# A change to a kernel

A Trainium2 kernel in raw Bass. Each change is traced through the code before it is run; then its result is given, and at the end why.

## The inputs

From the reference program:

~~~python
kernel_name = 'mk_conv_seq_d2_conv_nchw256_44d5bb'
~~~

The reference program's inputs, by name, type and shape:

~~~text
x: float32 [4, 256, 64, 64]
L0_conv_wq: float32 [32, 256]
L0_conv_bq: float32 [32]
L0_conv_wk: float32 [32, 256]
L0_conv_bk: float32 [32]
L0_conv_wv: float32 [256, 256]
L0_conv_bv: float32 [256]
L0_conv_gamma: float32 [1]
L1_conv_norm_g: float32 [256]
L1_conv_norm_b: float32 [256]
L1_conv_in_w: float32 [772, 256]
L1_conv_conv_w: float32 [512, 4]
L1_conv_conv_b: float32 [512]
L1_conv_dt_bias: float32 [4]
L1_conv_A_log: float32 [4]
L1_conv_Dp: float32 [4]
L1_conv_rms_w: float32 [256]
L1_conv_out_w: float32 [256, 256]
L1_conv_se1_w: float32 [64, 256]
L1_conv_se1_b: float32 [64]
L1_conv_se2_w: float32 [256, 64]
L1_conv_se2_b: float32 [256]
~~~

## The kernel

This version passes the check below. Parts that the changes do not touch are left out, as marked.

~~~python
from contextlib import ExitStack
import concourse.bass as bass
from concourse import mybir
ALU = mybir.AluOpType
ACT = mybir.ActivationFunctionType
AX = mybir.AxisListType
F32 = mybir.dt.float32
F16 = mybir.dt.float16
I32 = mybir.dt.int32
P = 128
B, C, N = 4, 256, 4096
CH = C // P
D = C // 8
BLK = 512
NB = N // BLK
G = B * NB
HALF = BLK // 2
HB = N // HALF
# ... lines 19 to 22 left out
QT = BLK // P
KT = N // P
NST, HD, NH = 128, 64, 4
CONVD = C + 2 * NST
CM = CONVD // P
TAPS = 4
HALO = TAPS - 1
TH = QT * NH
RING = 4
P32S = 3
QS = 3
PSHIFT = 14 * 0.6931471805599453
MROW = 256.0
STK = 3 * D
VW = C + 2
EXPMASK = 0x7F800000
# ... lines 39 to 48 stand in the diff
K_Y = (4, 8, 12, 17)
K_SUM = (6, 10, 14, 19)
K_SQ = (8, 12, 16, 21)
K_XT = (13, 30)
K_XB = 4
K_RMS = 22
K_YN = (27, 28)
K_LN = 1
K_BN = 20
ATANH = (0.24393908557512392, 0.21398560403658082, 0.28620207414998045, 0.39998711246772783, 0.666666790264323, 2.0)
AHEAD = 10
PAIRS = STEPS // 2
K_PARTS_FIRST, K_MR_FIRST, K_QR_FIRST = PAIRS, PAIRS + 1, PAIRS + 2
K_PARTS, K_MR, K_QR = STEPS - AHEAD, STEPS - AHEAD + 2, STEPS - AHEAD + 3
T_PROJ, D_PROJ = 36, 24
# ... lines 64 to 75 left out
        return None
    b, t = (s - MIX_SLOT) // NB, (s - MIX_SLOT) % NB * SLOT + K - T_MIX
    return (b, t // D_MIX) if b < B - 1 and t >= 0 and t % D_MIX == 0 and t // D_MIX < NB else None
def stat_at(s, K):
    b = s // NB + 1
    return (b, K // 4) if s % NB == 0 and b < B and K % 4 == 2 else None
def gate_at(s):
    return (s - MIX_SLOT) // NB if s >= MIX_SLOT and (s - MIX_SLOT) % NB == 0 else None
def fills_at(s, K):
    out = []
    A, Bk, O = s - 1, s - 2, s - 3
    if K == K_OUT and 0 <= O < G:
        out += [("out", O, 0), ("out", O, 1)]
    if 0 <= A < G:
        if K == K_X1T:
# ... lines 91 to 105 stand in the diff
    if 0 <= Bk < G:
        for c in range(QT):
            if K == K_CB[c]:
                out += [("cb", Bk, c)]
            if K == K_Y[c]:
                out += [("y", Bk, c), ("st", Bk, c)]
        if K == K_YT:
            out += [("yT", Bk, 0), ("yT", Bk, 1)]
    if s < G:
        for r in range(2):
            if K == K_XT[r]:
                out += [("xT", 2 * s + r, 0)]
        if not s and K < 2 * NB - V_FIRST:
            out += [("v", *divmod(V_FIRST + K, 2))]
        if K == (K_MR if s else K_MR_FIRST) or K == STEPS + K_MR and 2 * s + 2 < NHALF:
# ... lines 121 to 155 left out
def conv_attention_mamba_kernel(nc, x, wqkT, bqk, wvT, wv, gamma, inT, wqk, conv_w, conv_b,
                                dt_bias, A_log, Dp, outT, se1T, se1_b, se2T, columns, out):
    ctx = ExitStack()
    with ctx:
        def sb(name, shape, dt=F32):
            return ctx.enter_context(nc.sbuf_tensor(name, shape, dt))
        def ps(name, shape=(P, 512)):
            return ctx.enter_context(nc.psum_tensor(name, list(shape), F32))
        def sem(name):
            return ctx.enter_context(nc.semaphore(name))
        def dram(name, shape, dt=F32):
            return nc.dram_tensor(name, shape, dt, kind="Internal").ap()
        v_hi = sb("v_hi", [P, KT, VW], F16)
        v_lo = sb("v_lo", [P, KT, C], F16)
        kst = [sb(f"kst{r}", [STK + 2, N], F16) for r in range(2)]
        qs = [sb(f"qs{r}", [STK + 2, HALF], F16) for r in range(QS)]
        p32 = sb("p32", [P, P32S, BLK])
        p_hi = sb("p_hi", [P, RING, BLK], F16)
        p_lo = sb("p_lo", [P, RING, BLK], F16)
        maxes = sb("maxes", [P, 2, 2, NB // 2])
        mcol = sb("mcol", [P, 2, 2])
# ... lines 177 to 183 stand in the diff
        cols = sb("cols", [P, 5, CH])
        gcol, bcol, rmscol, bvcol, s2col = (cols[:, k, :] for k in range(5))
        se1b = sb("se1b", [C // 4, 1])
        cw = sb("cw", [P, CM, TAPS])
        cb = sb("cb", [P, CM])
        bqk_sb = sb("bqk_sb", [2 * D, 1])
        gam = sb("gam", [P, 1])
        gbv = sb("gbv", [P, CH])
        dtb = sb("dtb", [P, NH])
        alog = sb("alog", [P, NH])
        arow = sb("arow", [P, NH])
        dcol = sb("dcol", [P, NH])
        ident = sb("ident", [P, P])
        ident4 = sb("ident4", [P, NH, P])
        identh = sb("identh", [P, P], F16)
        zrow = sb("zrow", [TH, P])
        wmax = sb("wmax", [P, 5])
        wmaxa = sb("wmaxa", [P, 5])
        xmax = sb("xmax", [P, NB])
        xmaxa = sb("xmaxa", [P, NB])
        scs = sb("scs", [P, 2, 8])
        sci = sb("sci", [P, 8], I32)
        qkscale = sb("qkscale", [2 * D, 2])
        work = sb("work", [P, 16 * BLK])
        x0 = work[:, :].rearrange("p (h n) -> p h n", h=CH)
        x1 = work[:, 0:1024].rearrange("p (t c) -> p t c", t=QT)
        u = work[:, 1024:2048].rearrange("p (t c) -> p t c", t=QT)
# ... lines 211 to 218 stand in the diff
        qkf = sb("qkf", [2 * D, BLK])
        qk_hi = sb("qk_hi", [2 * D, BLK], F16)
        qk_lo = sb("qk_lo", [2 * D, BLK], F16)
        xr = sb("xr", [P, CH, BLK])
        xT = sb("xT", [P, 2, 2, C])
        x1c = sb("x1c", [P, CH, BLK])
        og = sb("og", [P, CH, BLK])
        mix_x = sb("mix_x", [P, CH, BLK])
        mix_o = sb("mix_o", [P, CH, BLK])
        rden = sb("rden", [P, 2, 2])
        bst = sb("bst", [P, QT, 6])
        mv = sb("mv", [P, QT, 2])
        nw = sb("nw", [P, 5, QT])
        nwi = nw[:, :, :].bitcast(I32)
# ... lines 233 to 238 left out
        dtt = sb("dtt", [P, 8, TH])
        dt16 = sb("dt16", [P, 2, TH])
        dA16 = sb("dA16", [P, TH])
        cum16 = sb("cum16", [P, TH])
        dAr = sb("dAr", [TH, P])
        cumr = sb("cumr", [TH, P])
        totb = sb("totb", [P, TH])
        lt = sb("lt", [P, NH, P])
        mt = sb("mt", [P, NH, P])
        xsB = sb("xsB", [P, QT, C + NST])
# ... lines 249 to 251 left out
        S = sb("S", [P, C])
        Sd = sb("Sd", [P, C])
        yt = sb("yt", [P, 2, 2, C])
# ... lines 255 to 276 left out
        p_cv = ps("p_cv")
        rows_d = dram("rows_d", (G, TH * P))
        tot_d = dram("tot_d", (G, TH))
# ... lines 280 to 317 left out
        q_ready = sem("q_ready")
        et_ready = sem("et_ready")
        exp_done = sem("exp_done")
        hi_done = sem("hi_done")
        lo_dve = sem("lo_dve")
        lo_pool = sem("lo_pool")
        pv_done = sem("pv_done")
        xb_ready = sem("xb_ready")
        xT_done = sem("xT_done")
        x1_done = sem("x1_done")
        filled = sem("filled")
        ln_guess = sem("ln_guess")
        ln_ready = sem("ln_ready")
        u_done = sem("u_done")
# ... lines 332 to 338 stand in the diff
        dt_ready = sem("dt_ready")
        dA_done = sem("dA_done")
        dAr_done = sem("dAr_done")
        cum_ready = sem("cum_ready")
        rows_ready = sem("rows_ready")
        cum16_done = sem("cum16_done")
        rows_stored = sem("rows_stored")
        rows_loaded = sem("rows_loaded")
        xbc_filled = sem("xbc_filled")
        tap_done = sem("tap_done")
        halo_done = sem("halo_done")
        conv_done = sem("conv_done")
        tanh_done = sem("tanh_done")
        silu_done = sem("silu_done")
        ztanh_done = sem("ztanh_done")
        zs_done = sem("zs_done")
        xsB_done = sem("xsB_done")
# ... lines 356 to 363 left out
        y_ready = sem("y_ready")
# ... lines 365 to 375 left out
        gate_ready = sem("gate_ready")
        mix_loaded = sem("mix_loaded")
        mix_done = sem("mix_done")
        out_stored = sem("out_stored")
        last_loaded = [sem(f"last_loaded{j}") for j in range(NB)]
        xv = x.rearrange("b (h p) n -> b p h n", p=P)
        ov = out.rearrange("b (h p) n -> b p h n", p=P)
        w_first = [(wnat[:, 0:2 * C].rearrange("p (h n) -> p h n", h=2), wv.rearrange("(h p) n -> p h n", p=P)),
                   (wnat[0:D, 2 * C:3 * C], wqk[0:D, :]),
                   (wnat[0:D, 3 * C:4 * C], wqk[D:2 * D, :]),
                   (wmax[0:D, 3:4], bqk[0:D].rearrange("(p a) -> p a", a=1)),
                   (wmax[0:D, 4:5], bqk[D:2 * D].rearrange("(p a) -> p a", a=1)),
                   (wqkT_sb[:, :, :], wqkT.rearrange("(h p) n -> p h n", p=P)),
                   (wvT_sb[:, :, :], wvT.rearrange("(h p) n -> p h n", p=P)),
# ... lines 390 to 396 stand in the diff
                   (cw[:, :, :], conv_w.rearrange("(m p) k -> p m k", p=P)),
                   (cb[:, :], conv_b),
                   (se1b[:, :], se1_b.rearrange("(p a) -> p a", a=1)),
                   (dtb[:, :], dt_bias.partition_broadcast(P)),
                   (alog[:, :], A_log.partition_broadcast(P)),
                   (dcol[:, :], Dp.partition_broadcast(P))]
        block = ctx.enter_context(nc.Block())
        qk_bank = [pl[0][:, :], pl[1][:, :], p_et[:, :], p_cv[:, :], p_mx[:, 0, :], p_mx[:, 1, :], acc[:, 0, :],
                   acc[:, 1, :]]
        def emptied(key):
# ... lines 407 to 414 stand in the diff
                "se2": (gate_raw, g + 1),
            }[name]
        def bank(key):
            return pl[PLACE[key] % 2]
        def n_filled(key):
            return PLACE[key] + 1
        def wait(e, semaphore, value):
            if value > 0:
                e.wait_ge(semaphore, value)
        def pool_lows(n):
            h, k = divmod(n, STEPS)
            return h * len(POOL_LOW) + sum(1 for q in POOL_LOW if q <= k)
        def by_pool(n):
            return n % STEPS in POOL_LOW
# ... lines 429 to 441 left out
        def _(e):
            def load_xr(s):
                wait(e, filled, n_filled(("xT", 2 * s - 1, 0)) if s else 0)
                e.dma_start(xr[:, :, :], xv[s // NB, :, :, s % NB * BLK:(s % NB + 1) * BLK]).then_inc(xr_loaded, 16)
            def load_xin(b, j, q):
                before = q - 2
                if before >= 0:
# ... lines 449 to 451 left out
                    else:
                        e.wait_ge(filled, n_filled(("v", pb * NB + r - NB, 1)))
# ... lines 454 to 538 left out
            for s in range(SLOTS):
                b = s // NB + 1
                for K in range(SLOT):
# ... lines 542 to 546 left out
                    if s == G and K == K_X1T + 2:
                        load_last()
                    if K == K_OUT + 1 and 0 <= s - 3 < G - LAST:
                        e.wait_ge(og_done, 2 * (s - 3) + 2)
                        e.dma_start(og_d[s - 3], og[:, :, :]).then_inc(og_stored, 16)
                    if K == K_X1T + 1 and 0 <= s - 1 < G - 1:
                        e.wait_ge(x1c_done, 2 * (s - 1) + 2)
                        e.dma_start(x1_d[s - 1], x1c[:, :, :]).then_inc(x1_stored, 16)
                    if K == K_CUM and 0 <= s - 1 < G:
# ... lines 556 to 583 left out
        def _(e):
# ... lines 585 to 594 left out
            for h in range(NH):
# ... lines 596 to 613 left out
            def sources(g, c):
                n = g * QT + c
                e.wait_ge(xsB_done, n + 1)
                e.wait_ge(dt_ready, g + 1)
                wait(e, filled, n_filled(("y", (n - 2) // QT, (n - 2) % QT)) if n >= 2 else 0)
                wait(e, xw_ready, n - 1)
                e.tensor_tensor(xsd[:, c % 2, :].rearrange("p (h d) -> p h d", h=NH),
                                xsB[:, c, 0:C].rearrange("p (h d) -> p h d", h=NH),
                                dt16[:, g % 2, c * NH:(c + 1) * NH].unsqueeze(2).to_broadcast([P, NH, HD]),
                                ALU.mult).then_inc(xsd_ready, 1)
                wait(e, yt_ready, n - 1)
                e.tensor_tensor(xd[:, c % 2, :].rearrange("p (h d) -> p h d", h=NH),
                                xsB[:, c, 0:C].rearrange("p (h d) -> p h d", h=NH),
                                dcol[:, :].unsqueeze(2).to_broadcast([P, NH, HD]), ALU.mult).then_inc(xd_ready, 1)
            def decays(g, c):
# ... lines 629 to 631 left out
                wait(e, filled, n_filled(("st", (n - 1) // QT, (n - 1) % QT)) if n else 0)
                e.tensor_tensor(xw[:, :].rearrange("p (h d) -> p h d", h=NH),
                                xsd[:, c % 2, :].rearrange("p (h d) -> p h d", h=NH),
                                lt[:, :, P - 1:P].to_broadcast([P, NH, HD]), ALU.mult).then_inc(xw_ready, 1)
# ... lines 636 to 639 left out
                e.tensor_tensor(Sd[:, :].rearrange("p (h d) -> p h d", h=NH),
                                S[:, :].rearrange("p (h d) -> p h d", h=NH),
                                totb[:, c * NH:(c + 1) * NH].unsqueeze(2).to_broadcast([P, NH, HD]),
                                ALU.mult).then_inc(Sd_ready, 1)
            def newton(w):
                for _ in range(3):
# ... lines 646 to 649 left out
                    e.tensor_scalar(w[:, 1, :], w[:, 1, :], -0.5, 1.5, ALU.mult, ALU.add)
# ... lines 651 to 662 left out
            def softplus(g, part):
                if part == 0:
                    if g == 0:
                        e.wait_ge(cols_ready, 1)
                    e.wait_ge(dtz_ready, g + 1)
                    e.tensor_tensor(dtt[:, 5, :], dtt[:, 4, :], dtt[:, 4, :], ALU.mult)
                    e.drain()
                    e.tensor_scalar(dtt[:, 6, :], dtt[:, 5, :], ATANH[0], None, ALU.mult)
                if part in (1, 2):
                    for a in ATANH[1:3] if part == 1 else ATANH[3:5]:
                        e.drain()
                        e.tensor_scalar(dtt[:, 6, :], dtt[:, 6, :], a, None, ALU.add)
                        e.drain()
                        e.tensor_tensor(dtt[:, 6, :], dtt[:, 6, :], dtt[:, 5, :], ALU.mult)
                if part == 3:
                    e.drain()
                    e.tensor_scalar(dtt[:, 6, :], dtt[:, 6, :], ATANH[5], None, ALU.add)
                    e.drain()
                    e.tensor_tensor(dtt[:, 6, :], dtt[:, 6, :], dtt[:, 4, :], ALU.mult)
                    e.drain()
                    e.tensor_tensor(dt16[:, g % 2, :], dtt[:, 6, :], dtt[:, 3, :], ALU.add)
                    e.drain()
                    wait(e, dA_done, g)
                    e.tensor_tensor(dtt[:, 7, :].rearrange("p (t h) -> p t h", h=NH),
                                    dt16[:, g % 2, :].rearrange("p (t h) -> p t h", h=NH),
                                    arow[:, :].unsqueeze(1).to_broadcast([P, QT, NH]), ALU.mult).then_inc(dt_ready, 1)
            def outputs(g, c):
                n = g * QT + c
                e.wait_ge(yt_ready, n + 1)
# ... lines 692 to 700 stand in the diff
                if 0 <= s - 1 < G and K == K_LN + 2:
                    norm(s - 1)
                g = s - 2
                if 0 <= g < G:
                    if K == K_RMS + 1:
                        root_mean(g)
                    for c in range(QT):
                        if K == K_SRC[c]:
                            sources(g, c)
                        if K == K_CB[c]:
                            decays(g, c)
                        if K == K_SUM[c]:
                            outputs(g, c)
                if 0 <= s - 1 < G and K_DT + 3 <= K < K_DT + 7:
                    softplus(s - 1, K - K_DT - 3)
# ... lines 716 to 725 left out
        def _(e):
# ... lines 727 to 731 left out
            def v_high(b, j, t):
                n = 2 * (b * NB + j) + t
                key = ("v", b * NB + j, t)
                e.wait_ge(filled, n_filled(key))
# ... lines 736 to 741 left out
                e.activation(dst, bank(key)[:, :].rearrange("p (n c) -> p n c", n=2), ACT.Copy,
                             scale=scs[:, b % 2, 0:1]).then_inc(v_hi_done, 1)
# ... lines 744 to 761 left out
            def x_tokens(h):
                key = ("xT", h, 0)
                e.wait_ge(filled, n_filled(key))
                wait(e, x1_done, (h - 1) * 2)
                e.activation(xT[:, h % 2], bank(key)[:, :].rearrange("p (t c) -> p t c", t=2),
                             ACT.Copy).then_inc(xT_done, 1)
            def stage_a(g, K):
                if K == K_X1T:
# ... lines 770 to 776 left out
                    for h in range(CH):
                        key = ("x1T", g, h)
                        e.wait_ge(filled, n_filled(key))
                        wait(e, x1_stored, g * 16)
                        e.activation(x1c[:, h, :], bank(key)[:, :], ACT.Copy).then_inc(x1c_done, 1)
                for r in range(2):
                    if K == K_U[r]:
                        e.wait_ge(ln_ready, g + 1)
                        wait(e, filled, n_filled(("uT", g - 1, 1)) if g else 0)
                        for t in (2 * r, 2 * r + 1):
                            ins = e.activation(u[:, t, :], x1[:, t, :], ACT.Identity, bias=nw[:, 4, t:t + 1],
                                               scale=nw[:, 3, t:t + 1])
                        ins.then_inc(u_done, 1)
                if K == K_UT:
# ... lines 791 to 797 stand in the diff
                    e.wait_ge(dtabs_ready, g + 1)
                    e.activation(dtt[:, 2, :], dtt[:, 1, :], ACT.Exp, scale=-1.0).then_inc(dtexp_done, 1)
                if K == K_DAT - 2:
                    e.wait_ge(dt_ready, g + 1)
                    wait(e, filled, n_filled(("dAT", g - 1, 0)) if g else 0)
                    e.activation(dA16[:, :], dtt[:, 7, :], ACT.Exp).then_inc(dA_done, 1)
                for m in range(CM):
                    if K == K_XBC[m]:
                        e.wait_ge(xbc_filled, g * CM + m + 1)
                        e.wait_ge(halo_done, g + 1)
                        e.activation(xbc[:, m, HALO:HALO + BLK], p_cv[:, :], ACT.Copy)
                        e.activation(p_cv[:, :], p_cv[:, :], ACT.Identity, bias=cb[:, m:m + 1],
                                     scale=cw[:, m, HALO:TAPS]).then_inc(tap_done, 1)
                    if K == K_XBC[m] + 3:
                        n = g * CM + m
# ... lines 813 to 825 stand in the diff
                        e.wait_ge(filled, n_filled(key))
                        wait(e, filled, n_filled(("st", g - 1, QT - 1)) if g else 0)
                        wait(e, xd_ready, g * QT)
                        e.activation(xsB[:, c, :], bank(key)[:, 0:C + NST], ACT.Copy).then_inc(xsB_done, 1)
            def stage_b(g, K):
                for c in range(QT):
                    if K == K_SQ[c]:
                        n = g * QT + c
                        e.wait_ge(y_ready, n + 1)
                        wait(e, rms_ready, g)
                        wait(e, sq_done, n)
                        e.activation(sq[:, :], y[:, c, :], ACT.Square, accum_out=ms[:, c:c + 1]).then_inc(sq_done, 1)
                for r in range(2):
                    if K == K_YN[r]:
                        e.wait_ge(rms_ready, g + 1)
                        for t in (2 * r, 2 * r + 1):
                            ins = e.activation(y[:, t, :], y[:, t, :], ACT.Copy, scale=rw[:, 3, t:t + 1])
                        ins.then_inc(yn_done, 1)
                if K == K_YT:
                    for h in range(CH):
                        key = ("yT", g, h)
                        e.wait_ge(filled, n_filled(key))
                        wait(e, filled, n_filled(("out", g - 1, 1)) if g else 0)
                        e.activation(yT[:, h, :], bank(key)[:, :], ACT.Copy, scale=rmscol[:, h:h + 1])\
                            .then_inc(yT_done, 1)
            def stage_out(g):
                b, i = divmod(g, NB)
                for h in range(CH):
                    key = ("out", g, h)
                    e.wait_ge(filled, n_filled(key))
# ... lines 856 to 861 left out
                    e.activation(dst[:, h, :], bank(key)[:, :], ACT.Copy,
                                 accum_out=pacc[:, b % 2, h, i:i + 1]).then_inc(og_done, 1)
            def gates(b, K):
                if K == 4:
                    key = ("se1", b, 0)
                    e.wait_ge(filled, n_filled(key))
                    e.activation(hdn[:, :], bank(key)[0:C // 4, 0:1], ACT.Relu, bias=se1b[:, :],
                                 scale=1.0 / N).then_inc(hdn_ready, 1)
                if K == 7:
                    key = ("se2", b, 0)
                    e.wait_ge(filled, n_filled(key))
                    wait(e, mix_done, b * NB)
                    for h in range(CH):
                        ins = e.activation(gate[:, h:h + 1], bank(key)[:, h:h + 1], ACT.Identity,
# ... lines 876 to 878 left out
                    e.activation(gate[:, :], gate[:, :], ACT.Tanh, scale=0.5).then_inc(gate_th, 1)
            def step(s, K):
# ... lines 881 to 884 left out
                if K == K_OUT and 0 <= s - 3 < G:
# ... lines 886 to 906 left out
            for j in range(NB):
                e.wait_ge(qk_filled, j + 1)
                wait(e, qk_split, j - 1)
                e.activation(th[0:2 * D, j % 2, :], qk_bank[j][0:2 * D], ACT.Identity, bias=scs[0:2 * D, 1, 0:1],
                             scale=qkscale[:, 0:1]).then_inc(qkf_done, 1)
# ... lines 912 to 922 left out
        def _(e):
            e.wait_ge(w_loaded, 16 * len(w_first))
            def begin(key):
                n = PLACE[key]
                if n >= 2:
                    e.wait_ge(*emptied(FILLS[n - 2]))
                return pl[n % 2]
            def x_slice(b, j):
                return x0[:, :, j * BLK:(j + 1) * BLK] if b == 0 else xin[(2 * NB * (b - 1) + NB + j) % 2][:, :, :]
            def qk(b, j):
# ... lines 933 to 935 left out
                else:
                    o = begin(("qk", b * NB + j, 0))
                    e.wait_ge(xin_loaded[j % 2], (NB * (b - 1) + NB // 2 + j // 2 + 1) * 16)
                xs = x_slice(b, j)
                for h in range(CH):
                    mm = e.matmul(o[0:2 * D, :], wqkT_sb[:, h, :], xs[:, h, :], start=(h == 0), stop=(h == CH - 1))
                mm.then_inc(filled if b else qk_filled, 1)
            def values_of(b, j, t):
                o = begin(("v", b * NB + j, t))
                xs = x_slice(b, j)
                for k in range(2):
                    tok = (2 * t + k) * P
                    for h in range(CH):
                        mm = e.matmul(o[:, k * C:(k + 1) * C], xs[:, h, tok:tok + P],
                                      wvT_sb[:, h, :], start=(h == 0), stop=(h == CH - 1))
                mm.then_inc(filled, 1)
            def max_pair(h, n):
# ... lines 953 to 960 left out
                for r in range(2):
                    kb = 2 * pair + r
                    mm = e.matmul(p_mx[:, r, :], qs[h % QS][0:STK, t * P:(t + 1) * P],
                                  kst[h // HB % 2][0:STK, kb * BLK:(kb + 1) * BLK], start=True, stop=True)
                mm.then_inc(mx_ready, 1)
            def max_rows(h):
                o = begin(("mr", h, 0))
                e.wait_ge(m_ready, h + 1)
                for t in range(2):
                    mm = e.matmul(o[STK:STK + 2, t * P:(t + 1) * P], mparts[:, h % 2, t, :], identh[:, :],
                                  start=True, stop=True)
                mm.then_inc(filled, 1)
            def energies(n):
# ... lines 974 to 979 left out
                for kk in range(2):
                    tile = 2 * k + kk
                    mm = e.matmul(p_et[:, kk * HALF:(kk + 1) * HALF], kst[h // HB % 2][:, tile * P:(tile + 1) * P],
                                  qs[h % QS][:, :], start=True, stop=True)
                mm.then_inc(et_ready, 1)
            def values(n):
# ... lines 986 to 1003 left out
                for t in range(2):
                    for kk in range(2):
                        at = kk * HALF + t * P
                        mm = e.matmul(acc[:, t, 0:C + 1], p_lo[:, r, at:at + P], v_hi[:, 2 * k + kk, 0:C + 1],
                                      start=False, stop=(k == STEPS - 1 and kk == 1))
                mm.then_inc(pv_done, 1)
            def turn(key, src, h):
                o = begin(key)
                for t in range(QT):
                    mm = e.transpose(o[:, t * P:(t + 1) * P], src[:, t, h * P:(h + 1) * P], ident[:, :])
                mm.then_inc(filled, 1)
            def fill(key):
# ... lines 1016 to 1018 left out
                elif name == "v":
                    values_of(*divmod(g, NB), i)
                elif name == "mr":
                    max_rows(g)
                elif name == "xT":
                    o = begin(key)
                    e.wait_ge(xb_ready, (g // 2 + 1) * CH)
                    for t in range(2):
                        for h in range(CH):
                            tok = (g % 2 * 2 + t) * P
                            mm = e.transpose(o[:, t * C + h * P:t * C + (h + 1) * P], xr[:, h, tok:tok + P],
                                             ident[:, :])
                    mm.then_inc(filled, 1)
                elif name == "x1T":
                    e.wait_ge(x1_done, 4 * g + 4)
                    turn(key, x1, i)
# ... lines 1035 to 1054 stand in the diff
                    e.wait_ge(dA_done, g + 1)
                    e.transpose(o[0:TH, 0:P], dA16[:, :], ident[:, :]).then_inc(filled, 1)
                elif name == "cumT":
                    o = begin(key)
                    e.wait_ge(cum_ready, g + 1)
                    e.transpose(o[:, 0:TH], cumr[:, :], ident[0:TH, 0:TH]).then_inc(filled, 1)
                elif name == "xsB":
                    o = begin(key)
                    e.wait_ge(silu_done, g * CM + 3)
                    for m in range(CM - 1):
                        mm = e.transpose(o[:, m * P:(m + 1) * P], xc[:, m, i * P:(i + 1) * P], ident[:, :])
                    mm.then_inc(filled, 1)
                elif name == "cb":
                    o = begin(key)
                    e.wait_ge(silu_done, (g + 1) * CM)
                    e.matmul(o[:, 0:P], xc[:, 2, i * P:(i + 1) * P], xc[:, 3, i * P:(i + 1) * P],
                             start=True, stop=True).then_inc(filled, 1)
                elif name == "y":
                    n = g * QT + i
                    o = begin(key)
# ... lines 1075 to 1079 left out
                    for h in range(NH):
                        mm = e.matmul(o[:, h * HD:(h + 1) * HD], mt[:, h, :], xsd[:, i % 2, h * HD:(h + 1) * HD],
                                      start=True, stop=True)
                    mm.then_inc(filled, 1)
                elif name == "st":
                    o = begin(key)
                    e.wait_ge(xw_ready, g * QT + i + 1)
                    e.matmul(o[:, 0:C], xsB[:, i, C:C + NST], xw[:, :], start=True, stop=True).then_inc(filled, 1)
                elif name == "yT":
                    e.wait_ge(yn_done, 2 * g + 2)
                    turn(key, y, i)
                elif name == "out":
                    e.wait_ge(yT_done, 2 * g + 2)
                    o = begin(key)
                    for h in range(CH):
                        mm = e.matmul(o[:, :], outT_sb[:, h, i * P:(i + 1) * P], yT[:, h, :],
                                      start=(h == 0), stop=(h == CH - 1))
                    mm.then_inc(filled, 1)
                elif name == "se1":
                    o = begin(key)
                    e.wait_ge(pooled_ready, g + 1)
                    for h in range(CH):
                        mm = e.matmul(o[0:C // 4, 0:1], se1T_sb[:, h, :], pools[:, h:h + 1],
                                      start=(h == 0), stop=(h == CH - 1))
                    mm.then_inc(filled, 1)
                elif name == "se2":
                    o = begin(key)
                    e.wait_ge(hdn_ready, g + 1)
                    for h in range(CH):
                        mm = e.matmul(o[:, h:h + 1], se2T_sb[:, h * P:(h + 1) * P], hdn[:, :], start=True, stop=True)
                    mm.then_inc(filled, 1)
# ... lines 1111 to 1117 stand in the diff
                n = s * SLOT + K
                if s < G:
                    energies(n + 3)
                    for of in pairs_at(*divmod(n, STEPS)):
                        max_pair(*of)
                if s == 1 and K == 0:
                    e.wait_ge(w2_loaded, 16 * len(w_later))
                for key in fills_at(s, K):
                    fill(key)
                if 0 <= s - 1 < G:
                    for m in range(CM):
                        if K == K_XBC[m]:
                            convolve(s - 1, m)
                if s < G:
# ... lines 1132 to 1152 left out
        def _(e):
# ... lines 1154 to 1187 left out
            def scales(b):
# ... lines 1189 to 1196 left out
                v.tensor_tensor(sc[:, 3:5], sc[:, 3:5], wmaxa[:, 3:5], ALU.add)
# ... lines 1198 to 1200 left out
                v.tensor_scalar(sc[:, 0:1].bitcast(I32), sci[:, 2:3], -1.0, float((2 * 127 + 14) << 23),
                                ALU.mult, ALU.add)
                v.tensor_tensor(sci[:, 5:6], sci[:, 4:5], sci[:, 3:4], ALU.subtract)
                e.drain()
                v.tensor_scalar(sci[:, 6:7], sci[:, 5:6], 0.5, float(ONEBITS), ALU.mult, ALU.add)
# ... lines 1206 to 1210 left out
                v.tensor_scalar(qkscale[D:2 * D, r:r + 1].bitcast(I32), sci[D:2 * D, 7:8], -1.0, float(2 * ONEBITS),
                                ALU.mult, ALU.add)
                v.reciprocal(sc[:, 6:7], sc[:, 0:1])
# ... lines 1214 to 1218 left out
            def qk_split_of(b, j):
                n = b * NB + j
                key = ("qk", n, 0)
                e.wait_ge(filled, n_filled(key))
                v.tensor_scalar(qkf[:, :], bank(key)[0:2 * D, :], bqk_sb[:, :], qkscale[:, b % 2:b % 2 + 1],
                                ALU.add, ALU.mult).then_inc(qkf_done, 1)
# ... lines 1225 to 1229 left out
            def v_low(b, j, t):
# ... lines 1231 to 1238 left out
                v.scalar_tensor_tensor(lo, bank(("v", b * NB + j, t))[:, :].rearrange("p (n c) -> p n c", n=2),
# ... lines 1240 to 1244 left out
            def max_parts(h):
# ... lines 1246 to 1249 left out
                v.tensor_scalar(mcol[:, 1, :], mcol[:, 0, :], -PSHIFT, 1.0 / MROW, ALU.add, ALU.mult)
                e.drain()
                wait(e, filled, n_filled(("mr", h - 2, 0)) if h >= 2 else 0)
# ... lines 1253 to 1256 left out
            def query_rows(h):
                key = ("mr", h, 0)
                e.wait_ge(filled, n_filled(key))
                v.tensor_copy(qs[h % QS][STK:STK + 2, :], bank(key)[STK:STK + 2, 0:HALF]).then_inc(q_ready, 1)
# ... lines 1261 to 1267 left out
            def attended(h):
                if not h:
                    e.wait_ge(filled, n_filled(("v", NB - 1, 1)))
                g, r = divmod(h, 2)
                e.wait_ge(pv_done, (h + 1) * STEPS)
                v.reciprocal(rden[:, 0, :], acc[:, :, C:C + 1].rearrange("p t a -> p (t a)"))
                e.wait_ge(xT_done, h + 1)
                if g and r == 0:
                    e.wait_ge(u_done, 2 * g)
                    e.wait_ge(filled, n_filled(("x1T", g - 1, 1)))
# ... lines 1278 to 1280 left out
                for t in range(2):
                    v.scalar_tensor_tensor(x1[:, 2 * r + t, :], acc[:, t, 0:C], rden[:, 1, t:t + 1], xT[:, r, t, :],
                                           ALU.mult, ALU.add).then_inc(x1_done, 1)
# ... lines 1284 to 1287 left out
            def rsqrt_guess(w, wi, src, scale, eps):
                v.tensor_scalar(w[:, 0, :], src, scale, eps, ALU.mult, ALU.add)
                e.drain()
                v.tensor_scalar(wi[:, 1, :], wi[:, 0, :], 1, None, ALU.logical_shift_right)
                e.drain()
                return v.tensor_scalar(wi[:, 3, :], wi[:, 1, :], -1.0, float(0x5F3759DF), ALU.mult, ALU.add)
            def stage_a(g, K):
                if K == 1:
                    bn(1)
                    e.drain()
                    wait(e, ln_ready, g)
                    for t in range(QT):
                        v.bn_aggr(mv[:, t, :], bst[:, t, :])
                if K == K_LN:
# ... lines 1302 to 1325 stand in the diff
                            e.wait_ge(tap_done, g * CM + m + 1)
                        for j in ((2, 1) if K == K_XBC[m] + 1 else (0,)):
                            e.drain()
                            ins = v.scalar_tensor_tensor(p_cv[:, :], xbc[:, m, j:j + BLK], cw[:, m, j:j + 1],
                                                         p_cv[:, :], ALU.mult, ALU.add)
                        if K == K_XBC[m] + 2:
                            ins.then_inc(conv_done, 1)
                    if K == K_XBC[m] + 3:
                        e.wait_ge(tanh_done, g * CM + m + 1)
                        if g:
                            e.wait_ge(filled, n_filled(("xsB", g - 1, QT - 1) if m < 2 else
                                                       ("cb", g - 1, QT - 1) if m == 2 else ("y", g - 1, QT - 1)))
                        v.scalar_tensor_tensor(xc[:, m, :], th[:, m % 2, :], 1.0, p_cv[:, :], ALU.add, ALU.mult)\
                            .then_inc(silu_done, 1)
                if K == K_XBC[CM - 1] + 4:
                    e.drain()
                    if (g + 1) % NB:
# ... lines 1343 to 1355 stand in the diff
                    wait(e, rows_stored, g * 32)
                    v.tensor_copy(dAr[:, :], bank(key)[0:TH, 0:P]).then_inc(dAr_done, 1)
                    e.drain()
                    wait(e, filled, n_filled(("cumT", g - 1, 0)) if g else 0)
                    v.tensor_tensor_scan(cumr[:, :], dAr[:, :], zrow[:, :], 1.0, ALU.mult, ALU.add)\
                        .then_inc(cum_ready, 1)
                    e.drain()
                    v.memset(dAr[:, 0:1], 0.0).then_inc(rows_ready, 1)
                if K == K_CUM:
                    key = ("cumT", g, 0)
                    e.wait_ge(filled, n_filled(key))
                    v.tensor_copy(cum16[:, :], bank(key)[:, 0:TH]).then_inc(cum16_done, 1)
            def stage_b(g, K):
                for c in range(QT):
                    n = g * QT + c
                    if K == K_SRC[c]:
                        e.wait_ge(rows_loaded, (g + 1) * 32)
                        wait(e, xw_ready, n)
                        v.tensor_tensor_scan(lt[:, :, :].rearrange("p h i -> p (h i)"),
                                             dAb[:, c * NH * P:(c + 1) * NH * P],
                                             ident4[:, :, :].rearrange("p h i -> p (h i)"), 0.0, ALU.mult, ALU.add)\
                            .then_inc(lt_ready, 1)
                    if K == K_CB[c]:
                        key = ("cb", g, c)
                        e.wait_ge(filled, n_filled(key))
                        e.wait_ge(lt_ready, n + 1)
                        v.tensor_tensor(mt[:, :, :], bank(key)[:, 0:P].unsqueeze(1).to_broadcast([P, NH, P]),
                                        lt[:, :, :], ALU.mult).then_inc(mt_ready, 1)
                    if K == K_Y[c]:
                        key = ("y", g, c)
                        e.wait_ge(filled, n_filled(key))
                        e.wait_ge(xd_ready, n + 1)
                        wait(e, y_ready, n - 1)
                        ins = v.tensor_tensor(yt[:, c % 2, 0, :], bank(key)[:, 0:C], xd[:, c % 2, :], ALU.add)
                        if not (first(g) and c == 0):
                            ins = v.tensor_tensor(yt[:, c % 2, 1, :].rearrange("p (h d) -> p h d", h=NH),
                                                  bank(key)[:, C:2 * C].rearrange("p (h d) -> p h d", h=NH),
                                                  cum16[:, c * NH:(c + 1) * NH].unsqueeze(2).to_broadcast([P, NH, HD]),
# ... lines 1394 to 1396 left out
                        e.wait_ge(filled, n_filled(key))
                        if first(g) and c == 0:
                            wait(e, Sd_ready, sd_count(g - 1, QT - 1))
                            v.tensor_copy(S[:, :], bank(key)[:, 0:C]).then_inc(S_ready, 1)
                        else:
                            e.wait_ge(Sd_ready, sd_count(g, c))
                            v.tensor_tensor(S[:, :], bank(key)[:, 0:C], Sd[:, :], ALU.add).then_inc(S_ready, 1)
# ... lines 1404 to 1407 left out
            def mix(b, j):
                g = b * NB + j
                e.wait_ge(mix_loaded, (g + 1) * 32)
                for h in range(CH):
                    ins = v.scalar_tensor_tensor(mix_o[:, h, :], mix_o[:, h, :], gate[:, h:h + 1], mix_x[:, h, :],
                                                 ALU.mult, ALU.add)
                ins.then_inc(mix_done, 1)
            def gates(b, K):
                if K == 2:
                    e.wait_ge(og_done, 2 * (b + 1) * NB)
                    v.tensor_reduce(pools[:, :], pacc[:, b % 2], AX.X, ALU.add).then_inc(pooled_ready, 1)
                if K == 9:
                    e.wait_ge(gate_th, b + 1)
                    v.tensor_scalar(gate[:, :], gate[:, :], 0.5, 0.5, ALU.mult, ALU.add).then_inc(gate_ready, 1)
                    e.drain()
            def step(s, K):
# ... lines 1424 to 1437 left out
                elif s == G and K == 0:
# ... lines 1439 to 1490 left out
            for j in range(NB):
                if j < NB - 1:
                    e.wait_ge(last_loaded[j], 32 if j < NB - LAST else 16)
                for h in range(CH):
                    ins = v.scalar_tensor_tensor(last_og[j][:, h, :], last_og[j][:, h, :], gate[:, h:h + 1],
                                                 last_x1[j][:, h, :], ALU.mult, ALU.add)
                ins.then_inc(mix_done, 1)
def kernel(**inputs):
# ... lines 1499 to 1505 left out
    arrs = {
# ... lines 1507 to 1509 left out
        "inT": a["L1_conv_in_w"].T, "wqk": wqk,
# ... lines 1511 to 1528 left out
~~~

## The check

Each version is built for the chip and then run in the instruction-level simulator with its race detector on. The run must end, and the outputs must be finite and agree with the reference within bounds. A version can fail by a data race, a semaphore race, a deadlock, NaN or inf, wrong values, a read of memory that it has not written, or a refusal by the build. The simulator fills memory that was never written with NaN and refuses most reads of bytes that still belong to an earlier tile.

## Change 1, to the kernel above

~~~diff
--- before.py
+++ after.py
@@ -39,10 +39,10 @@
 ONEBITS = 127 << 23
 GROUP = KT // NB
 POOL_LOW = tuple(range(STEPS))
-K_X1T, K_UT, K_DT, K_DAT, K_CUM, K_YT, K_OUT = 2, 9, 10, 21, 23, 30, 0
+K_X1T, K_UT, K_DT, K_DAT, K_CUM, K_YT, K_OUT = 2, 9, 14, 24, 26, 30, 0
 K_U = (6, 7)
 K_XBC = (11, 16, 21, 26)
-K_Z = (22, 24)
+K_Z = (10, 12, 13, 14)
 K_XSB = (25, 27, 28, 29)
 K_SRC = (1, 5, 9, 13)
 K_CB = (2, 6, 10, 14)
@@ -91,15 +91,13 @@
             out += [("x1T", A, 0), ("x1T", A, 1)]
         if K == K_UT:
             out += [("uT", A, 0), ("uT", A, 1)]
-        if K == K_DT:
-            out += [("dt", A, 0)]
         if K == K_DAT:
             out += [("dAT", A, 0)]
         if K == K_CUM:
             out += [("cumT", A, 0)]
-        for r in range(2):
-            if K == K_Z[r]:
-                out += [("z", A, r)]
+        for t in range(QT):
+            if K == K_Z[t]:
+                out += [("z", A, t)]
         for c in range(QT):
             if K == K_XSB[c]:
                 out += [("xsB", A, c)]
@@ -177,7 +175,8 @@
         mparts = sb("mparts", [P, 2, 2, 2], F16)
         wqkT_sb = sb("wqkT_sb", [P, CH, 2 * D])
         wvT_sb = sb("wvT_sb", [P, CH, C])
-        inT_sb = sb("inT_sb", [P, CH, 2 * C + 2 * NST + NH])
+        inT_sb = sb("inT_sb", [P, CH, CONVD])
+        inz_sb = sb("inz_sb", [P, CH, C + NH])
         outT_sb = sb("outT_sb", [P, CH, C])
         se1T_sb = sb("se1T_sb", [P, CH, C // 4])
         se2T_sb = sb("se2T_sb", [C // 4, C])
@@ -211,8 +210,9 @@
         y = work[:, 2048:3072].rearrange("p (t c) -> p t c", t=QT)
         uT = work[:, 3072:4096].rearrange("p (h n) -> p h n", h=CH)
         yT = work[:, 4096:5120].rearrange("p (h n) -> p h n", h=CH)
-        zt = work[:, 5120:6144].rearrange("p (t c) -> p t c", t=QT)
+        zt0 = work[:, 5120:6144].rearrange("p (t c) -> p t c", t=QT)
         dAb = work[:, 6144:8192]
+        zt = [zt0, sb("zt1", [P, QT, C])]
         xin = [sb(f"xin{r}", [P, CH, BLK]) for r in range(2)]
         vst_hi = sb("vst_hi", [P, GROUP, C], F16)
         vst_lo = sb("vst_lo", [P, GROUP, C], F16)
@@ -332,7 +332,6 @@
         x1c_done = sem("x1c_done")
         x1_stored = sem("x1_stored")
         uT_done = sem("uT_done")
-        dtin_done = sem("dtin_done")
         dtabs_ready = sem("dtabs_ready")
         dtexp_done = sem("dtexp_done")
         dtz_ready = sem("dtz_ready")
@@ -390,7 +389,9 @@
                    (bqk_sb[:, :], bqk.rearrange("(p a) -> p a", a=1)),
                    (gam[:, :], gamma.partition_broadcast(P))]
         w_later = [(cols[:, :, :], columns),
-                   (inT_sb[:, :, :], inT.rearrange("(h p) n -> p h n", p=P)),
+                   (inT_sb[:, :, :], inT[:, C:C + CONVD].rearrange("(h p) n -> p h n", p=P)),
+                   (inz_sb[:, :, 0:C], inT[:, 0:C].rearrange("(h p) n -> p h n", p=P)),
+                   (inz_sb[:, :, C:C + NH], inT[:, C + CONVD:C + CONVD + NH].rearrange("(h p) n -> p h n", p=P)),
                    (outT_sb[:, :, :], outT.rearrange("(h p) n -> p h n", p=P)),
                    (se1T_sb[:, :, :], se1T.rearrange("(h p) n -> p h n", p=P)),
                    (se2T_sb[:, :], se2T),
@@ -407,8 +408,8 @@
             name, g, i = key
             return {
                 "out": (og_done, 2 * g + i + 1), "x1T": (x1c_done, 2 * g + i + 1),
-                "uT": (uT_done, 2 * g + i + 1), "dt": (dtin_done, g + 1), "dAT": (dAr_done, g + 1),
-                "cumT": (cum16_done, g + 1), "z": (zs_done, 2 * g + i + 1), "xsB": (xsB_done, QT * g + i + 1),
+                "uT": (uT_done, 2 * g + i + 1), "dAT": (dAr_done, g + 1),
+                "cumT": (cum16_done, g + 1), "z": (zs_done, QT * g + i + 1), "xsB": (xsB_done, QT * g + i + 1),
                 "cb": (mt_ready, QT * g + i + 1), "y": (yt_ready, QT * g + i + 1), "st": (S_ready, QT * g + i + 1),
                 "yT": (yT_done, 2 * g + i + 1), "xT": (xT_done, g + 1), "mr": (q_ready, g + 1),
                 "qk": (qkf_done, g + 1), "v": (v_lo_done, 2 * g + i + 1), "se1": (hdn_ready, g + 1),
@@ -692,9 +693,9 @@
                 if not (first(g) and c == 0):
                     e.tensor_tensor(yt[:, c % 2, 0, :], yt[:, c % 2, 0, :], yt[:, c % 2, 1, :], ALU.add)
                     e.drain()
-                e.wait_ge(zs_done, 2 * g + 2)
+                e.wait_ge(zs_done, QT * g + c + 1)
                 wait(e, filled, n_filled(("yT", g - 1, 1)) if g else 0)
-                e.tensor_tensor(y[:, c, :], yt[:, c % 2, 0, :], zt[:, c, :], ALU.mult).then_inc(y_ready, 1)
+                e.tensor_tensor(y[:, c, :], yt[:, c % 2, 0, :], zt[g % 2][:, c, :], ALU.mult).then_inc(y_ready, 1)
             def step(s, K):
                 if s < G:
                     low(s * SLOT + K + 2)
@@ -791,7 +792,7 @@
                     for h in range(CH):
                         key = ("uT", g, h)
                         e.wait_ge(filled, n_filled(key))
-                        wait(e, filled, n_filled(("z", g - 1, 1)) if g else 0)
+                        wait(e, filled, n_filled(("z", g - 1, QT - 1)) if g else 0)
                         e.activation(uT[:, h, :], bank(key)[:, :], ACT.Identity, bias=bcol[:, h:h + 1],
                                      scale=gcol[:, h:h + 1]).then_inc(uT_done, 1)
                 if K == K_DT + 1:
@@ -813,13 +814,12 @@
                         e.wait_ge(conv_done, n + 1)
                         wait(e, silu_done, n - 1)
                         e.activation(th[:, m % 2, :], p_cv[:, :], ACT.Tanh).then_inc(tanh_done, 1)
-                for r in range(2):
-                    if K == K_Z[r]:
-                        key = ("z", g, r)
+                for t in range(QT):
+                    if K == K_Z[t]:
+                        key = ("z", g, t)
                         e.wait_ge(filled, n_filled(key))
-                        wait(e, y_ready, g * QT)
-                        e.activation(zt[:, 2 * r:2 * r + 2, :], bank(key)[:, :].rearrange("p (t c) -> p t c", t=2),
-                                     ACT.Tanh, scale=0.5).then_inc(ztanh_done, 1)
+                        wait(e, y_ready, (g - 1) * QT)
+                        e.activation(zt[g % 2][:, t, :], bank(key)[:, 0:C], ACT.Tanh, scale=0.5).then_inc(ztanh_done, 1)
                 for c in range(QT):
                     if K == K_XSB[c]:
                         key = ("xsB", g, c)
@@ -1035,20 +1035,12 @@
                 elif name == "uT":
                     e.wait_ge(u_done, 2 * g + 2)
                     turn(key, u, i)
-                elif name == "dt":
+                elif name == "z":
                     e.wait_ge(uT_done, 2 * g + 2)
                     o = begin(key)
-                    for t in range(QT):
-                        for h in range(CH):
-                            mm = e.matmul(o[:, t * NH:(t + 1) * NH], uT[:, h, t * P:(t + 1) * P],
-                                          inT_sb[:, h, C + CONVD:C + CONVD + NH], start=(h == 0), stop=(h == CH - 1))
-                    mm.then_inc(filled, 1)
-                elif name == "z":
-                    o = begin(key)
-                    for t in range(2):
-                        for h in range(CH):
-                            mm = e.matmul(o[:, t * C:(t + 1) * C], uT[:, h, (2 * i + t) * P:(2 * i + t + 1) * P],
-                                          inT_sb[:, h, 0:C], start=(h == 0), stop=(h == CH - 1))
+                    for h in range(CH):
+                        mm = e.matmul(o[:, 0:C + NH], uT[:, h, i * P:(i + 1) * P], inz_sb[:, h, :],
+                                      start=(h == 0), stop=(h == CH - 1))
                     mm.then_inc(filled, 1)
                 elif name == "dAT":
                     o = begin(key)
@@ -1111,7 +1103,7 @@
             def convolve(g, m):
                 wait(e, silu_done, g * CM + m)
                 for h in range(CH):
-                    mm = e.matmul(p_cv[:, :], inT_sb[:, h, C + m * P:C + (m + 1) * P], uT[:, h, :],
+                    mm = e.matmul(p_cv[:, :], inT_sb[:, h, m * P:(m + 1) * P], uT[:, h, :],
                                   start=(h == 0), stop=(h == CH - 1))
                 mm.then_inc(xbc_filled, 1)
             def step(s, K):
@@ -1302,24 +1294,6 @@
                     wait(e, u_done, 2 * g)
                     e.drain()
                     rsqrt_guess(nw, nwi, mv[:, :, 1], 1.0, 1e-5).then_inc(ln_guess, 1)
-                if K == K_DT:
-                    key = ("dt", g, 0)
-                    e.wait_ge(filled, n_filled(key))
-                    wait(e, dt_ready, g)
-                    v.tensor_tensor(dtt[:, 0, :].rearrange("p (t h) -> p t h", h=NH),
-                                    bank(key)[:, 0:TH].rearrange("p (t h) -> p t h", h=NH),
-                                    dtb[:, :].unsqueeze(1).to_broadcast([P, QT, NH]), ALU.add).then_inc(dtin_done, 1)
-                    e.drain()
-                    v.scalar_tensor_tensor(dtt[:, 1, :], dtt[:, 0, :], -1.0, dtt[:, 0, :], ALU.mult, ALU.max)\
-                        .then_inc(dtabs_ready, 1)
-                    v.tensor_scalar(dtt[:, 3, :], dtt[:, 0, :], 0.0, None, ALU.max)
-                if K == K_DT + 2:
-                    e.wait_ge(dtexp_done, g + 1)
-                    v.tensor_scalar(dtt[:, 4, :], dtt[:, 2, :], 2.0, None, ALU.add)
-                    e.drain()
-                    v.reciprocal(dtt[:, 5, :], dtt[:, 4, :])
-                    e.drain()
-                    v.tensor_tensor(dtt[:, 4, :], dtt[:, 2, :], dtt[:, 5, :], ALU.mult).then_inc(dtz_ready, 1)
                 for m in range(CM):
                     if K in (K_XBC[m] + 1, K_XBC[m] + 2):
                         if K == K_XBC[m] + 1:
@@ -1343,13 +1317,28 @@
                         v.tensor_copy(xbc[:, :, 0:HALO], xbc[:, :, BLK:BLK + HALO]).then_inc(halo_done, 1)
                     else:
                         v.memset(xbc[:, :, 0:HALO], 0.0).then_inc(halo_done, 1)
-                for r in range(2):
-                    if K == K_Z[r]:
-                        key = ("z", g, r)
-                        e.wait_ge(ztanh_done, 2 * g + r + 1)
-                        v.scalar_tensor_tensor(zt[:, 2 * r:2 * r + 2, :], zt[:, 2 * r:2 * r + 2, :], 1.0,
-                                               bank(key)[:, :].rearrange("p (t c) -> p t c", t=2), ALU.add, ALU.mult)\
-                            .then_inc(zs_done, 1)
+                for t in range(QT):
+                    if K == K_Z[t]:
+                        key = ("z", g, t)
+                        e.wait_ge(filled, n_filled(key))
+                        if t == 0:
+                            wait(e, dt_ready, g)
+                        v.tensor_tensor(dtt[:, 0, t * NH:(t + 1) * NH], bank(key)[:, C:C + NH], dtb[:, :], ALU.add)
+                        e.wait_ge(ztanh_done, QT * g + t + 1)
+                        v.scalar_tensor_tensor(zt[g % 2][:, t, :], zt[g % 2][:, t, :], 1.0, bank(key)[:, 0:C],
+                                               ALU.add, ALU.mult).then_inc(zs_done, 1)
+                if K == K_DT:
+                    e.drain()
+                    v.scalar_tensor_tensor(dtt[:, 1, :], dtt[:, 0, :], -1.0, dtt[:, 0, :], ALU.mult, ALU.max)\
+                        .then_inc(dtabs_ready, 1)
+                    v.tensor_scalar(dtt[:, 3, :], dtt[:, 0, :], 0.0, None, ALU.max)
+                if K == K_DT + 2:
+                    e.wait_ge(dtexp_done, g + 1)
+                    v.tensor_scalar(dtt[:, 4, :], dtt[:, 2, :], 2.0, None, ALU.add)
+                    e.drain()
+                    v.reciprocal(dtt[:, 5, :], dtt[:, 4, :])
+                    e.drain()
+                    v.tensor_tensor(dtt[:, 4, :], dtt[:, 2, :], dtt[:, 5, :], ALU.mult).then_inc(dtz_ready, 1)
                 if K == K_DAT:
                     key = ("dAT", g, 0)
                     e.wait_ge(filled, n_filled(key))
~~~

### Trace

1. Hunks in order.
   - Constants: `K_DT` goes 10→14, `K_DAT` 21→24, `K_CUM` 23→26. `K_Z` becomes four steps (10, 12, 13, 14).
   - `fills_at`: the "dt" key goes and "z" has four keys per block.
   - SBUF: `inT_sb` is cut to CONVD columns, `inz_sb` holds C+NH, and `zt` becomes a list of `zt0` (in `work`) and a new `zt1`.
   - Semaphore `dtin_done` is removed. `w_later` gets three loads in place of one.
   - `emptied`: z is `QT * g + i + 1` on `zs_done`.
   - Pool `outputs`: waits per chunk and reads `zt[g % 2]`.
   - ACT: the uT wait names z(g-1, 3), and four tanh reads take 256 columns each.
   - PE: one z matmul pair per tile writes `o[:, 0:C + NH]`; `convolve` indexes change.
   - DVE: the dt add moves into the z loop, and the dt chain moves after it.

2. Shapes. CONVD = 256+256 = 512. The old inT width is 2·256+2·128+4 = 772, and 512+260 = 772, so the weights keep their bytes. `inT[:, C:C + CONVD]` is columns 256..767, and `inT[:, 768:772]` supplies the dt columns. `convolve` with m = 3 reads 384..511, inside 512. The matmul output is 260 fp32 = 1040 bytes, inside one 2 KiB bank. The only growth is `zt1`, 4·256·4 = 4096 bytes per partition; the full total cannot be formed from the printed lines.

3. Are the new weights loaded before use? PE has `e.wait_ge(w2_loaded, 16 * len(w_later))` at s = 1, K = 0, and the length counts the added entries. The first z fill is s = 1, K = 10. `dtb` is in the same list, and DVE reads it after `filled` of a z that follows that wait. Closed.

4. What waits went with the removed "dt" fill? It held `uT_done` before the first reader of uT. The z branch now has `e.wait_ge(uT_done, 2 * g + 2)`, first met at K = 10. `convolve(s - 1, 0)` at K = 11 comes later on PE, so it also sees a finished uT.

5. Can uT be overwritten while `convolve` m = 1..3 (K = 16, 21, 26) still reads it, now that the last z is at K = 14? ACT writes uT(g) after `n_filled(("uT", g, h))`, whose transposes PE issues in the next slot. The Trainium skill's TensorE page states that matmuls start and complete in program order. ACT also passes the `xbc_filled` wait for m = 3 in the earlier slot. Both order it.

6. The two zt buffers. For g = 2, ACT waits `y_ready` ≥ (2-1)·4 = 4, which means all four chunks of g = 0, the last user of `zt[0]`. For g = 1 the wait value is 0 and `zt1` is fresh. For g = 31 it is 120, covering g = 29. Pool waits `zs_done` ≥ 4g+c+1 before its read, and DVE makes these increments in order. `zt0` overlays x0, but z(0) depends through u on `x1_done`, and DVE's `attended(0)` waits for the last v fill of batch 0. No stale read follows.

7. The dt chain. For t = 0 DVE has `wait(e, dt_ready, g)`, so Pool's reads of `dtt[:, 3]` and `dtt[:, 4]` for g-1 are done. Writes to `dtt[:, 0]` occur at K = 10, 12, 13, 14. At K = 14 the z loop stands before `if K == K_DT`, which starts with `e.drain()`. Then ACT's exp is at 15, DVE's `dtz_ready` at 16, softplus at 17..20, ACT's dA at 22, the dAT fill at 24 and cumT at 26. Each producer precedes its consumer.

8. Fill order and slots. At K = 12 PE fills z1, y2, st2. st2 sits two places after z1, so it waits `zs_done` of z1. DVE signals that in `stage_a`; if DVE ran `stage_b` first, it would wait in st2 for that very fill and hang. The deciding call order is in the left-out lines of DVE's `step`; `fills_at` puts A before Bk, which is compatible with stage_a first. At K = 13, z2 waits `yt_ready` of y2 and xT waits `S_ready`. At K = 14, z3 waits z2 and cb3 waits xT. No printed line closes a cycle.

9. ACT against DVE at K = 14: ACT waits `conv_done` for m = 0, set by DVE at K = 13, then does th and the tanh of z3. DVE waits `tanh_done`, then z3's `ztanh_done`, then runs the dt chain. ACT's `dtabs_ready` wait is at K = 15. No cross wait.

10. Who reads the z bank, and in what order? ACT does `e.wait_ge(filled, n_filled(key))`, then the tanh of `bank(key)[:, 0:C]`. DVE now does the same `filled` wait, then `v.tensor_tensor(dtt[:, 0, ...], bank(key)[:, C:C + NH], dtb...)`, and only afterwards `e.wait_ge(ztanh_done, QT * g + t + 1)`. In the old z code the `ztanh_done` wait stood before DVE's only read of the bank, and dt had a bank that DVE alone read.

11. Does some other wait separate the two? For g = 0, t = 0, both are released by the same `filled` increment. DVE's extra `dt_ready` wait has value 0, so `wait` emits nothing. ACT's wait on `y_ready` is negative there and also absent. For t = 1..3 DVE has passed `ztanh_done` of t-1 only. ACT has no wait on DVE's add; with `dtin_done` gone, that add increments nothing. So DVE's 4-column read and ACT's 256-column read of one bank, all four quadrants, are unordered.

12. Is reading against reading harmless, since the columns are disjoint and neither writes? The Trainium skill's PSUM page says it is not. ScalarE and VectorE on one bank × quadrant raise PSUM_COLLISION, reads against reads included, also at disjoint columns, and colliding readers mostly get wrong data. The finding stands as a bank conflict. Data order alone would be sound: `zs_done` follows both reads before PE reuses the bank.

13. Weighing. The one fault the printed lines show is the unordered ACT/DVE access to the z bank, first possible at slot 1, K = 10, and again for every tile. The unseen stage order at K = 12 is a lesser risk, and space is another. Values, weights and double buffering hold. The forecast is a bank conflict reported as a race; the remaining doubt is whether the detector counts two reads.

Verdict before the run: it fails with a data race (chance of passing: 40 in 100).

### Result

The version failed with a data race.

~~~text
PsumBankConflict: PSUM bank conflict (core 0): Activation READ(pl1) and the earlier DVE READ(pl1) both use PSUM bank 6, partitions 0-31, and nothing orders them: the earlier instruction is DVE instruction #167 and engine Activation is only synchronized with DVE instructions through #165.
Prior Instruction I-45795 : DVE TensorTensor wait:S[filled]>=30 out=[dt.float32@dtt_set:[[128, 128], [1, 4]]] in=[dt.float32@pl1_set+256:[[512, 128], [1, 4]], dt.float32@dtb_set:[[4, 128], [1, 4]]] op=AluOpType.add 
Current Instruction I-10048 : ACT Activation wait:S[filled]>=30 out=[dt.float32@work_set+5120:[[8192, 128], [1, 256]]] in=[dt.float32@pl1_set:[[512, 128], [1, 256]], 0, 0.5, 0] func=ActivationFunctionType.Tanh  update:S[ztanh_done]++1
~~~

## Trying a fix

Steps 10 to 12 found it. DVE #167 reads `bank(key)[:, C:C + NH]` and the Activation tanh reads `bank(key)[:, 0:C]`, both released by `filled` >= 30. The `ztanh_done` wait must precede DVE's first read of the z bank, as it did in the old z code.

~~~diff
--- before.py
+++ after.py
@@ -1324,6 +1324,6 @@
                         if t == 0:
                             wait(e, dt_ready, g)
+                        e.wait_ge(ztanh_done, QT * g + t + 1)
                         v.tensor_tensor(dtt[:, 0, t * NH:(t + 1) * NH], bank(key)[:, C:C + NH], dtb[:, :], ALU.add)
-                        e.wait_ge(ztanh_done, QT * g + t + 1)
                         v.scalar_tensor_tensor(zt[g % 2][:, t, :], zt[g % 2][:, t, :], 1.0, bank(key)[:, 0:C],
                                                ALU.add, ALU.mult).then_inc(zs_done, 1)
~~~

ACT's tanh now completes before either DVE read of the z bank, for all four tiles, and `zs_done` still follows both reads before PE refills it. DVE already made this wait with only the add before it, and ACT's tanh never waits on that add, so the swap adds no cycle. What remains is a second fault hidden by the first, most likely around the moved `K_DAT` and `K_CUM` steps in left-out lines. Chance of passing: 87 in 100.

The patched version deadlocked.

~~~text
DeadlockException: Deadlock detected!
simulate(): machine quiescent with 5 timeline(s) still parked — deadlock:
  Core 0: PE waits for DVE, DVE waits for PE.
  Core 0: PE is stuck at I-21899 (EventSemaphore, just before kernel.py:1079): zs_done (Sem185) is 5 and must be >= 6. DVE I-46021 (TensorScalarPtr, kernel.py:1328) would add 1, but comes 8 instructions after I-46011, where DVE is stuck; 122 more instructions would add to it.
  Core 0: DVE is stuck at I-46011 (EventSemaphore, just before kernel.py:1392): filled (Sem160) is 60 and must be >= 61. PE I-21900 (Matmult, kernel.py:1079) would add 1, but comes 1 instruction after I-21899, where PE is stuck; 1123 more instructions would add to it.
[cut]
~~~

### A second try, on top of the first

The bank conflict is gone; a deadlock it hid now shows. At K = 12 of slot 2 PE fills z(1,1), y(0,2), st(0,2), and the two banks alternate. So st(0,2), fill 61, first needs z(1,1) emptied: `zs_done` >= 1·4+1+1 = 6, and it is 5. DVE's increment for z(1,1) lies behind its own wait for `filled` >= 61, the one before the add into `S`. DVE therefore runs `stage_b` ahead of `stage_a`, the risk that step 8 left open. The change's 12 in `K_Z` set it off. A stage_a fill that DVE empties must not stand two places before a stage_b fill of the same step. Step 11 has no other fill in the printed part of `fills_at`; swapping the stages would need left-out lines.

~~~diff
--- before.py
+++ after.py
@@ -43,5 +43,5 @@
 K_U = (6, 7)
 K_XBC = (11, 16, 21, 26)
-K_Z = (10, 12, 13, 14)
+K_Z = (10, 11, 13, 14)
 K_XSB = (25, 27, 28, 29)
 K_SRC = (1, 5, 9, 13)
~~~

The order becomes z0, cb2 | z1 | y2, st2 | z2, xT | z3, cb3. Now z1 needs only z0, emptied at K = 10, and st2 needs z1, emptied at K = 11. At K = 14 cb3 needs xT or z2, both from K = 13. ACT's K = 11 copy from `p_cv` needs no z1 result. Slot 1 ran through without a stall. The risk left is a left-out projection fill appended after z2, xT or z3, cb3. Chance of passing: 80 in 100.

The patched version passed the check.

The run confirms the two hunks together; the patched version was not run on a chip. It cures both faults and gives up only the z fill at K = 12. The first hunk ran alone; the new `K_Z` never ran without it. "Step 11 has no other fill", where 11 is the value of K, is too wide: `K < 2 * NB - V_FIRST` may add a v fill there in slot 0, which has no z. The first forecast looked for the hidden fault at "`K_DAT` and `K_CUM`", a guess at left-out lines; it lay in `K_Z`.

## Why change 1 failed

Two rules decide the case. The Trainium skill's PSUM page states the first: ScalarE and VectorE on one bank × quadrant collide, two reads at disjoint columns included. In the passing kernel the `ztanh_done` wait preceded DVE's z read, and "dt" had its own fill, which only DVE read. A chip would be harmed whenever the reads overlap: the page reports PSUM_COLLISION and mostly wrong data for colliding readers. That was not run on a chip here.

The second rule follows from `begin`, which waits for `emptied(FILLS[n - 2])`. A fill needs the one two places earlier emptied, so the engine that empties the earlier one must not first wait for the later one. Before the change z was filled at K = 22 and 24, where `K_Y` and `K_CB` put no y, st or cb fill, so DVE's `stage_b` waited for none there.

The trace in hindsight. Steps 10 to 12 decided the first failure, and those three hold. The result settles step 13's doubt "whether the detector counts two reads": it does.

Step 8 named the second fault exactly: if DVE ran `stage_b` first, it would wait in st2 for the very fill that z1 blocks. Its "compatible with stage_a first" leaned the wrong way. The deadlock shows the opposite order, and step 13 weighed as a lesser risk a stall that was certain once the bank conflict was gone. The patched version has no z at K = 12.

The space doubt of step 2 is settled too, since the failing version built and reached the simulator with `zt1` in place.

To carry over. When a fill is packed so that ScalarE and VectorE both read the same quadrant of one PSUM bank, check that one of the two reads, even of disjoint columns, comes after a wait on the completion of the other; sharing the producer's `filled` wait orders neither reader against the other. When fills move to another step, also check the fill two places later against the order in which the emptying engine runs its stages.
